# A change to a kernel

A Trainium2 kernel in raw Bass. Each change is traced through the code before it is run; then its result is given, and at the end why.

## The inputs

From the reference program:

~~~python
kernel_name = 'mk_xattn_ffn_d2_seqx_r8_d462a8'
~~~

The reference program's inputs, by name, type and shape:

~~~text
x: float32 [16, 128, 128]
ctx_1024: float32 [16, 128, 128]
L0_xattn_WQ: float32 [128, 128]
L0_xattn_WK: float32 [128, 128]
L0_xattn_WV: float32 [128, 128]
L0_xattn_WO: float32 [128, 128]
L0_xattn_bO: float32 [128]
L0_ffn_rw1: float32 [128, 128]
L0_ffn_rb1: float32 [128]
L0_ffn_rw2: float32 [128, 8]
L0_ffn_rb2: float32 [8]
L0_ffn_ew1: float32 [8, 128, 256]
L0_ffn_eb1: float32 [8, 256]
L0_ffn_ew2: float32 [8, 256, 128]
L0_ffn_eb2: float32 [8, 128]
L1_xattn_Wq: float32 [128, 128]
L1_xattn_bq: float32 [128]
L1_xattn_Wk: float32 [128, 128]
L1_xattn_bk: float32 [128]
L1_xattn_Wv: float32 [128, 128]
L1_xattn_bv: float32 [128]
L1_xattn_Wo: float32 [128, 128]
L1_xattn_bo: float32 [128]
L1_ffn_sim_matrix: float32 [128, 16]
L1_ffn_gates: float32 [16]
L1_ffn_q_proj: float32 [16, 128, 128]
L1_ffn_k_proj: float32 [16, 128, 128]
L1_ffn_v_proj: float32 [16, 128, 128]
L1_ffn_o_proj: float32 [16, 128, 128]
~~~

## The kernel

This version passes the check below. Parts that the changes do not touch are left out, as marked.

~~~python
import concourse.bass as bass
from concourse import mybir
from contextlib import ExitStack
import numpy as np
F32, F32R, BF16, U32 = mybir.dt.float32, mybir.dt.float32r, mybir.dt.bfloat16, mybir.dt.uint32
ALU = mybir.AluOpType
ACT = mybir.ActivationFunctionType
# ... lines 8 to 13 stand in the diff
E0, H0 = 8, 256
HC = H0 // 128
E1 = 16
G, GT = 4, 4
GW = GT * S
EPS = 1e-5
TINY = 1e-24
SCALE = HD ** -0.5
SCALE1 = D ** -0.5
def r2(ap):
    return ap.bitcast(F32)
class Core:
# ... lines 26 to 34 stand in the diff
        return one
    def phase(self, build, a):
        self.sems = []
        self.phases += 1
        PASSED.append(self.sem(f"passed{self.phases}"))
        build(self.nc, self, a)
        self.nc.clear_and_free_semaphores(self.sems)
        self.nc.all_engine_barrier()
def chain(eng, sem):
    count = [0]
    def link(ins):
        count[0] += 1
        ins.then_inc(sem, 1)
        eng.wait_ge(sem, count[0])
    return link
PASSED = []
def stand(eng, sem, value):
    eng.wait_ge(sem, value)
    eng.sem_inc(PASSED[-1], 1)
def setup(nc, k, a):
    sb, sem = k.sb, k.sem
    k.ident = sb("ident", [128, 128])
# ... lines 57 to 65 left out
    k.rope = sb("rope", [128, 2, HD])
    k.wq, k.wkv, k.wo, k.bq, k.bkv, k.bo = [], [], [], [], [], []
# ... lines 68 to 77 left out
    k.bkv = sb("bkv", [128, 256])
# ... lines 79 to 99 left out
    s_load, s_pool, s_c = sem("setup_load"), sem("setup_pool"), sem("setup_dve")
    s_sq, s_n2, s_n2c, s_rn, s_e = (sem(n) for n in ("sim_sq_r", "sim_n2", "sim_n2c", "sim_rn", "gate_exp"))
# ... lines 102 to 105 left out
    with nc.Block() as block:
        @block.sync
        def _(sp):
# ... lines 109 to 112 left out
        def _(pool):
# ... lines 114 to 118 left out
            pool.tensor_tensor(nrm[:, 1, :], nrm[:, 0, :], k.mhalf[:, 0:E1], ALU.pow).then_inc(s_rn, 1)
        @block.vector
        def _(dve):
# ... lines 122 to 127 left out
            link(dve.tensor_copy(k.sel0[:], raws[:, 0:E0 * 128]))
            link(dve.tensor_copy(k.sel1[:], raws[:, E0 * 128:]))
            dve.wait_ge(s_n2, 1)
            dve.tensor_scalar(nrm[:, 0, :], k.bank[0][:, 0:E1], TINY, None, ALU.max).then_inc(s_n2c, 1)
# ... lines 132 to 134 left out
            link(dve.tensor_scalar(k.sig[:], k.sig[:], 1.0, None, ALU.add))
            link(dve.reciprocal(k.sig[:], k.sig[:]))
        @block.scalar
        def _(act):
            act.wait_ge(s_load, 16 * len(loads))
            act.activation(k.sig[:], k.gates[:], ACT.Exp, scale=-1.0).then_inc(s_e, 1)
        @block.tensor
        def _(pe):
            pe.wait_ge(s_pool, 3)
            pe.wait_ge(s_sq, 1)
            pe.matmul(k.bank[0][:, 0:E1], k.ones[:], sq[:], start=True, stop=True).then_inc(s_n2, 1)
# ... lines 146 to 185 stand in the diff
        def _(pool):
            for n in range(2):
                pool.memset(r2(k.kpad[n][:]), 0.0).then_inc(s_z, 1)
                pool.memset(r2(k.qpad[n][:]), 0.0).then_inc(s_z, 1)
                pool.memset(k.vaug[n][:], 0.0).then_inc(s_z, 1)
            pool.wait_ge(s_z, 6)
            for n in range(2):
                pool.memset(r2(k.kpad[n][:, :, NEGMAX:NEGMAX + 2]), 1.0).then_inc(s_z, 1)
                pool.memset(k.vaug[n][:, :, HD], 1.0).then_inc(s_z, 1)
            pool.wait_ge(s_z, 10)
        @block.vector
        def _(dve):
# ... lines 198 to 204 stand in the diff
    sem = lambda s: k.sem(f"L{n}_{s}")
    (xn_r, kv_r, kvc_r, xt_r, xtc_r, q_r, qc_r, kpad_r, ktr_r, kd_r, qpad_r, qtr_r, q1_r, vaug_r,
     s_r, max_r, slot_r, rez_r, q2tr_r, q2_r, st_r, exp_r, prob_r, pv_r, pvc_r, otr_r, on_r, ot_r, otc_r, op_r,
     res_r, var_r, rstd_r, kspin_r, khi_r, qspin_r, qhi_r, den_r, slot0_r, stat_r, bias_r, bo_r, qbias_r) = map(sem, (
        "xn", "kv", "kv_copied", "xT", "xT_copied", "q", "q_copied", "kpad", "k_turned", "kd",
# ... lines 210 to 230 stand in the diff
        @block.sync
        def _(sp):
            def load_ctx(b, par):
                if not early(b):
                    stand(sp, kv_r, b - 1)
                sp.dma_start(k.ctxc[:, par, :], ctxT[:, bass.ds(b * S, S)]).then_inc(ctx_in[par], 16)
            def apart(dst, src, done):
# ... lines 238 to 252 stand in the diff
                        sp.wait_ge(st_r, QUADS * (b - 1))
                    apart(k.q2exp[par], k.q2[par], q2exp_r[par])
            load_ctx(0, 0)
# ... lines 256 to 263 stand in the diff
                    stand(pool, kvc_r, p + 1)
                    src = k.kvraw[:, pp, 0:D]
                    if rope:
                        pool.tensor_tensor(src, src, k.bkv[:, 0:D], ALU.add).then_inc(bias_r, 1)
# ... lines 268 to 294 stand in the diff
        def _(act):
            def exps(s, quads):
                for q in quads:
                    act.wait_ge(st_r, QUADS * s + q + 1)
# ... lines 299 to 306 stand in the diff
                    if not early(p):
                        act.wait_ge(kpad_r, 2 * (p - 1))
                        act.wait_ge(vaug_r, p - 1)
                    act.activation(k.kvraw[:, pp, :], IN[:, 0:256], ACT.Copy).then_inc(kvc_r, 1)
# ... lines 311 to 346 stand in the diff
                        act.wait_ge(s_r, QUADS * (p - 1))
                    act.activation(k.q1[pp][:], TQ[:], ACT.Copy).then_inc(q1_r, 1)
# ... lines 349 to 356 stand in the diff
                    dve.reciprocal(k.rden[:, par, :], pv[:, :, HD]).then_inc(den_r, 1)
                    dve.wait_ge(den_r, t + 1)
                    if not early(t):
                        dve.wait_ge(ot_r, t - 1)
# ... lines 361 to 371 stand in the diff
                    dve.tensor_copy(slot[:, :, 0], k.negm[:, par, :]).then_inc(slot0_r, 1)
                    dve.wait_ge(slot0_r, b + 1)
                    dve.tensor_tensor(slot[:, :, 1], k.negm[:, par, :], r2(slot[:, :, 0]), ALU.subtract)\
                       .then_inc(slot_r, 1)
                if isin(p):
                    dve.wait_ge(qc_r, p + 1)
                    if not early(p):
                        dve.wait_ge(rez_r, p - 1)
                    src = k.qraw[:, pp, :]
                    if rope:
                        dve.tensor_tensor(src, src, k.bq[:], ALU.add).then_inc(qbias_r, 1)
                        dve.wait_ge(qbias_r, p + 1)
# ... lines 384 to 390 stand in the diff
                    xt = tile_of(k.x, t)
                    dve.tensor_tensor(xt, IN[:, 128:256], xt, ALU.add).then_inc(res_r, 1)
            norm(dve, k, 0, 0, k.xn[:, 0, :], stat_r, var_r, rstd_r, xn_r, None, 0)
# ... lines 394 to 401 stand in the diff
                            pe.wait_ge(max_r, QUADS * b + q - 1)
                        if n == 0:
                            pe.matmul(SC[q % 2][:], k.identb[:], k.mask_qk[:], start=True, stop=False,
                                      skip_group_check=True)
                        pe.matmul(SC[q % 2][:], k.q1[par][:, q, :], k.kexp[par][:, q, :, :], start=n == 1,
                                  stop=True, skip_group_check=n == 0).then_inc(s_r, 1)
                def pass2(quads):
# ... lines 409 to 426 stand in the diff
                        pe.wait_ge(qc_r, p)
                    if not early(t, 1):
                        pe.wait_ge(res_r, t)
# ... lines 430 to 470 stand in the diff
                        pe.wait_ge(kd_r, p + 1)
# ... lines 472 to 480 stand in the diff
                        pe.wait_ge(on_r, t + 1)
                    turn(pe, TQ, k.qpad[pp], k.identr, qtr_r)
            steps(pe, step)
def turn(pe, bank, pad, identr, done):
    for q in range(QUADS):
        mm = pe.matmul(bank[:, q * S:q * S + S], pad[:, PER * q:PER * q + PER, :], identr[:], start=True, stop=True)
    mm.then_inc(done, 1)
def split(eng, pad, src, hi, lo, first, count, done):
    s3 = src.rearrange("p (h d) -> p h d", d=HD)
    at = lambda n: pad[:, :, n * HD:n * HD + HD]
    eng.tensor_copy(at(hi[0]), s3).then_inc(first, 1)
    stand(eng, first, count + 1)
    eng.tensor_copy(at(hi[1]), r2(at(hi[0]))).then_inc(done, 1)
    eng.tensor_tensor(at(lo), s3, r2(at(hi[0])), ALU.subtract).then_inc(done, 1)
def spin(eng, k, src, which, sem, count):
    t1, t2 = k.rt[:, which, 0, :], k.rt[:, which, 1, :]
    v = lambda x: x.rearrange("p (h d) -> p h d", d=HD)
    half = HD // 2
    cos = k.rope[:, 0:1, :].broadcast_to([128, H, HD])
    sin = k.rope[:, 1:2, :]
    eng.tensor_tensor(v(t1), v(src), cos, ALU.mult).then_inc(sem, 1)
    eng.tensor_tensor(v(t2)[:, :, 0:half], v(src)[:, :, half:HD], sin[:, :, 0:half].broadcast_to([128, H, half]),
                      ALU.mult).then_inc(sem, 1)
    eng.tensor_tensor(v(t2)[:, :, half:HD], v(src)[:, :, 0:half], sin[:, :, half:HD].broadcast_to([128, H, half]),
                      ALU.mult).then_inc(sem, 1)
    eng.wait_ge(sem, count + 3)
    eng.tensor_tensor(t1, t1, t2, ALU.add).then_inc(sem, 1)
    stand(eng, sem, count + 4)
    return t1
def tile_of(t, b):
    return t[:, b, :] if isinstance(b, int) else t[:, bass.ds(b, 1), :].rearrange("p a d -> p (a d)")
def rstd(pool, k, b, par, var_r, rstd_r):
    stand(pool, var_r, b + 1)
# ... lines 514 to 529 stand in the diff
        "stat", "var", "rstd", "t", "kept", "tT", "tT_copied", "hr", "hr_silu", "logits", "logits_out", "copied"))
    E = E1 if n else E0
    def early(b, by=2):
        return isinstance(b, int) and b < by
    def steps(eng, step):
        for b in range(2):
            step(b, b)
        with eng.Fori(1, B // 2) as i:
            for par in range(2):
                step(i * 2 + par, par)
    with nc.Block() as block:
        @block.gpsimd
        def _(pool):
            def step(b, par):
                rstd(pool, k, b, par, var_r, rstd_r)
                if n:
                    pool.tensor_copy(tile_of(k.var, b), k.mv[:, par, 1:2]).then_inc(kept_r, 1)
                    stand(pool, ttc_r, b + 1)
                    pool.tensor_copy(tile_of(k.tT, b), k.xnT[:, par, :]).then_inc(copied_r, 1)
                else:
                    pool.wait_ge(t_r, b + 1)
                    pool.tensor_tensor(tile_of(k.x, b), tile_of(k.x, b), k.xn[:, par, :], ALU.add).then_inc(kept_r, 1)
            steps(pool, step)
        @block.vector
        def _(dve):
            def logits_out(b, par):
                dve.wait_ge(lg_r, b + 1)
                dve.tensor_copy(tile_of(k.lg[n], b), LGB[par][:, 0:E]).then_inc(lgc_r, 1)
            def step(b, par):
                if not early(b):
                    dve.wait_ge(kept_r, b - 1)
                norm(dve, k, b, par, k.xn[:, par, :], stat_r, var_r, rstd_r, t_r, tt_r, b - 1)
                if not early(b, 1):
                    logits_out(b - 1, 1 - par)
# ... lines 564 to 566 left out
        def _(act):
            def step(b, par):
                act.wait_ge(tt_r, b + 1)
                if not early(b):
                    act.wait_ge(lg_r, b - 1)
                    if n:
                        act.wait_ge(copied_r, b - 1)
                act.activation(k.xnT[:, par, :], TRB[:, 0:S], ACT.Copy).then_inc(ttc_r, 1)
                if not n:
                    act.activation(tile_of(k.tT, b), TRB[:, 0:S], ACT.Copy).then_inc(copied_r, 1)
                    act.wait_ge(hr_r, b + 1)
                    act.activation(k.ot[:, par, :], HRB[:, 0:S], ACT.Silu, bias=k.rb1[:]).then_inc(hrc_r, 1)
            steps(act, step)
        @block.tensor
        def _(pe):
            def step(b, par):
                pe.wait_ge(t_r, b + 1)
                if not early(b, 1):
                    pe.wait_ge(ttc_r if n else copied_r, b)
                pe.transpose(TRB[:, 0:S], k.xn[:, par, :], k.ident[:]).then_inc(tt_r, 1)
                pe.wait_ge(ttc_r, b + 1)
                if n:
                    if not early(b):
                        pe.wait_ge(lgc_r, b - 1)
                    pe.matmul(LGB[par][:, 0:E], k.xnT[:, par, :], k.sn[:], start=True, stop=True).then_inc(lg_r, 1)
                    return
                if not early(b, 1):
                    pe.wait_ge(hrc_r, b)
                pe.matmul(HRB[:, 0:S], k.rw1[:], k.xnT[:, par, :], start=True, stop=True).then_inc(hr_r, 1)
                pe.wait_ge(hrc_r, b + 1)
                if not early(b):
                    pe.wait_ge(lgc_r, b - 1)
                pe.matmul(LGB[par][:, 0:E], k.ot[:, par, :], k.rw2[:], start=True, stop=False)
                pe.matmul(LGB[par][:, 0:E], k.ones_row[:], k.rb2[:], start=False, stop=True).then_inc(lg_r, 1)
            steps(pe, step)
def routing(nc, k, n):
    sem = lambda s: k.sem(f"R{n}_{s}")
    E = E1 if n else E0
    lg, ex, sel, tmp, mx, idx = k.lg[n], k.ex[:, :, 0:E], k.sel[:, :, 0:E], k.tmp[:, :, 0:E], k.mx, k.idx
    chain_v, chain_p, for_pool, pooled, for_exp, exped, wpad_r, turned, out_r = map(sem, (
        "dve", "pool", "for_pool", "pooled", "for_exp", "exped", "wpad", "turned", "wT"))
    wide = lambda x: x.unsqueeze(2).broadcast_to([128, B, E])
    with nc.Block() as block:
        @block.gpsimd
        def _(pool):
# ... lines 612 to 623 left out
        def _(dve):
# ... lines 625 to 645 left out
            dve.tensor_tensor(ex, lg[:], wide(top), ALU.subtract).then_inc(for_exp, 1)
# ... lines 647 to 652 left out
            dve.tensor_tensor(k.wpad[:, :, E:2 * E], ex, r2(k.wpad[:, :, 0:E]), ALU.subtract).then_inc(wpad_r, 1)
        @block.scalar
        def _(act):
            act.wait_ge(for_exp, 1)
            act.activation(ex, ex, ACT.Exp).then_inc(exped, 1)
            for g in range(G):
                act.wait_ge(turned, g + 1)
                act.activation(k.wT[:, g * GW:(g + 1) * GW], k.bank[g][:], ACT.Copy).then_inc(out_r, 1)
        @block.tensor
        def _(pe):
            pe.wait_ge(wpad_r, 1)
            for g in range(G):
                for t in range(GT):
                    mm = pe.matmul(k.bank[g][:, t * S:t * S + S], k.wpad[:, g * GT + t, :], k.identr[:],
# ... lines 667 to 669 left out
def experts0(nc, k):
    sem = lambda s: k.sem(f"X0_{s}")
    WB, U, Y, T = k.bank[0:2], k.bank[2:4], k.bank[4], k.bank[5]
    wb_r, u_r, silu_r, hw_r, down_r, y_r, yc_r, yt_r, res_r = map(sem, (
        "wB", "up", "silu", "hw", "down", "y", "y_copied", "yT", "residual"))
    N = E0 * HC
    with nc.Block() as block:
        @block.vector
        def _(dve):
# ... lines 679 to 692 left out
        def _(act):
# ... lines 694 to 704 left out
        def _(pe):
            pe.sem_inc(down_r, CREDIT)
            with pe.Fori(0, G) as g:
                tT = k.tT[:, bass.ds(g * GT, GT), :]
                wT = k.wT[:, bass.ds(g * GW, GW)]
                def down(e):
                    for c in range(HC):
                        v = HC * e + c
                        pe.wait_ge(hw_r, g * N + v + 1 + CREDIT)
                        mm = pe.matmul(Y[:], k.ew2[:, e, c, :], k.hw[c][:], start=False, stop=v == N - 1)
# ... lines 715 to 717 left out
                for e in range(E0):
                    pe.wait_ge(hw_r, g * N + HC * e - 2 + CREDIT)
                    pe.matmul(WB[e % 2][:], k.sel0[:, e, :], wT, start=True, stop=True).then_inc(wb_r, 1)
# ... lines 721 to 731 left out
                for t in range(GT):
                    mm = pe.transpose(T[:, t * S:t * S + S], k.yT[:, t * S:t * S + S], k.ident[:])
                mm.then_inc(yt_r, 1)
def experts1(nc, k, a):
    sem = lambda s: k.sem(f"X1_{s}")
    QKV, WB, A, M, O = k.bank[0:3], k.bank[3:5], k.bank[5], k.bank[6], k.bank[7]
    (wb_r, z_r, used_r, qkv_r, qkvc_r, s_r, max_r, nms_r, exp_r, sum_r, p_r, pt_r, ptc_r, vn_r, vnc_r, o_r, oc_r,
     oT_r, oTc_r, out_r, put_r, sent_r) = map(sem, (
        "wB", "z", "z_used", "qkv", "qkv_copied", "scores", "max", "neg_max", "exp", "sum", "probs", "probsT",
        "probsT_copied", "v_turned", "v_copied", "o", "o_copied", "outT", "outT_copied", "out", "out_put", "sent"))
    N = 2 * E1
    with nc.Block() as block:
        @block.sync
        def _(sp):
            with sp.Fori(0, G) as g:
                stand(sp, put_r, g + 1)
                sp.dma_start(a["out"][:, bass.ds(g * GT, GT), :], k.x[:, bass.ds(g * GT, GT), :]).then_inc(sent_r, 16)
            sp.wait_ge(sent_r, 16 * G)
        @block.vector
        def _(dve):
            dve.sem_inc(z_r, CREDIT)
            dve.sem_inc(max_r, CREDIT)
            with dve.Fori(0, G) as g:
                def scaled(src, first):
                    for e in range(E1):
# ... lines 757 to 759 left out
                        dve.tensor_tensor(k.hw[v % 2][:], src, WB[v % 2][:], ALU.mult).then_inc(z_r, 1)
                scaled(k.tT[:, bass.ds(g * GT, GT), :].rearrange("p t s -> p (t s)"), 0)
                dve.wait_ge(s_r, g + 1)
                dve.tensor_reduce(k.nm4[:, 0:GT], A[:].rearrange("p (t s) -> p t s", s=S), AX.X, ALU.max,
                                  negate=True).then_inc(max_r, 1)
                dve.wait_ge(max_r, g + 1 + CREDIT)
                dve.tensor_scalar(k.nm4[:, 0:GT], k.nm4[:, 0:GT], SCALE1, None, ALU.mult).then_inc(nms_r, 1)
                dve.wait_ge(exp_r, GT * (g + 1))
                dve.reciprocal(k.nm4[:, 2 * GT:3 * GT], k.nm4[:, GT:2 * GT]).then_inc(sum_r, 1)
# ... lines 769 to 773 left out
                dve.tensor_copy(k.oT[:], A[:]).then_inc(oc_r, 1)
# ... lines 775 to 778 left out
                dve.tensor_tensor(xg, A[:].rearrange("p (t d) -> p t d", d=D), xg, ALU.add).then_inc(put_r, 1)
        @block.scalar
        def _(act):
            with act.Fori(0, G) as g:
                act.wait_ge(qkv_r, g + 1)
                for n in range(3):
                    act.activation(k.qkv[n][:], QKV[n][:], ACT.Copy).then_inc(qkvc_r, 1)
                act.wait_ge(vn_r, g + 1)
                act.activation(k.hs[1][:], M[:], ACT.Copy).then_inc(vnc_r, 1)
                act.wait_ge(nms_r, g + 1)
                for t in range(GT):
                    act.activation(k.hs[0][:, t * S:t * S + S], A[:, t * S:t * S + S], ACT.Exp, scale=SCALE1,
                                   bias=k.nm4[:, t:t + 1], accum_out=k.nm4[:, GT + t:GT + t + 1]).then_inc(exp_r, 1)
                act.wait_ge(pt_r, g + 1)
                act.activation(k.yT[:], M[:], ACT.Copy).then_inc(ptc_r, 1)
                act.wait_ge(oT_r, g + 1)
                act.activation(k.yT[:], O[:], ACT.Copy).then_inc(oTc_r, 1)
        @block.tensor
        def _(pe):
            pe.sem_inc(used_r, CREDIT)
            with pe.Fori(0, G) as g:
                wT = k.wT[:, bass.ds(g * GW, GW)]
                tile = lambda x, t: x[:, t * S:t * S + S]
                def weights(v):
                    pe.wait_ge(z_r, g * N + v - 2 + CREDIT)
                    pe.matmul(WB[v % 2][:], k.sel1[:, v % E1, :], wT, start=True, stop=True).then_inc(wb_r, 1)
                def experts(first, banks, projs):
                    weights(first)
                    for e in range(E1):
# ... lines 808 to 810 left out
                        for bank, proj in zip(banks, projs):
                            mm = pe.matmul(bank[:], proj[:, e, :], k.hw[(first + e) % 2][:], start=e == 0, stop=e == E1 - 1)
                        mm.then_inc(used_r, 1)
                experts(0, QKV, k.p1[0:3])
                pe.wait_ge(used_r, g * N + E1 + CREDIT)
                pe.sem_inc(qkv_r, 1)
                pe.wait_ge(qkvc_r, 3 * (g + 1))
                for t in range(GT):
                    mm = pe.matmul(tile(A, t), tile(k.qkv[0], t), tile(k.qkv[1], t), start=True, stop=True)
                mm.then_inc(s_r, 1)
                for t in range(GT):
                    mm = pe.transpose(tile(M, t), tile(k.qkv[2], t), k.ident[:])
                mm.then_inc(vn_r, 1)
                pe.wait_ge(p_r, g + 1)
                pe.wait_ge(vnc_r, g + 1)
                for t in range(GT):
                    mm = pe.transpose(tile(M, t), tile(k.hs[0], t), k.ident[:])
                mm.then_inc(pt_r, 1)
                pe.wait_ge(ptc_r, g + 1)
                for t in range(GT):
                    mm = pe.matmul(tile(A, t), tile(k.hs[1], t), tile(k.yT, t), start=True, stop=True)
                mm.then_inc(o_r, 1)
# ... lines 833 to 836 left out
                for t in range(GT):
                    mm = pe.transpose(tile(A, t), tile(k.yT, t), k.ident[:])
                mm.then_inc(out_r, 1)
def store(nc, k, a):
    s_out = k.sem("out")
    with nc.Block() as block:
        @block.sync
        def _(sp):
# ... lines 845 to 848 left out
          [lambda nc, k, a: attention(nc, k, a, 1)],
          [lambda nc, k, a: normed_tiles(nc, k, 1), lambda nc, k, a: routing(nc, k, 1),
           lambda nc, k, a: experts1(nc, k, a)]]
PHASES = sum(STAGES, [])
def program(nc, a):
    with ExitStack() as ctx:
        k = Core(nc, ctx)
        k.phase(setup, a)
        for p in PHASES:
# ... lines 858 to 863 stand in the diff
    o = {"x": i["x"].transpose(1, 0, 2), "ctxT": i["ctx_1024"].transpose(2, 0, 1).reshape(D, B * S)}
    for n, (q, kk, v, w, bo) in enumerate((("L0_xattn_WQ", "L0_xattn_WK", "L0_xattn_WV", "L0_xattn_WO", "L0_xattn_bO"),
                                    ("L1_xattn_Wq", "L1_xattn_Wk", "L1_xattn_Wv", "L1_xattn_Wo", "L1_xattn_bo"))):
        o |= {f"wqT{n}": i[q].T, f"wkT{n}": i[kk].T, f"wvT{n}": i[v].T, f"woT{n}": i[w].T, f"bo{n}": i[bo].reshape(D)}
    o |= {"bq": i["L1_xattn_bq"].reshape(D), "bk": i["L1_xattn_bk"].reshape(D), "bv": i["L1_xattn_bv"].reshape(D)}
    for n in ("rw1", "rb1", "rw2", "ew1", "eb1", "ew2", "eb2"):
        o[n] = i["L0_ffn_" + n]
    o["rb2"] = i["L0_ffn_rb2"].reshape(1, E0)
    o["rb1"] = o["rb1"].reshape(D, 1)
    o["ew1"] = o["ew1"].transpose(1, 0, 2)
    o["eb1"] = o["eb1"].reshape(E0, HC, 128).transpose(2, 0, 1)
    o["ew2"] = o["ew2"].reshape(E0, HC, 128, D).transpose(2, 0, 1, 3)
# ... lines 876 to 879 left out
    o["c_iota"] = np.tile(np.arange(E1, dtype=np.float32), (128, 1))
    ang = 2.0 * np.outer(np.arange(S), 1.0 / 10000.0 ** (np.arange(0, HD, 2) / HD))
# ... lines 882 to 885 left out
    sel = []
# ... lines 887 to 904 left out
~~~

## The check

Each version is built for the chip and then run in the instruction-level simulator with its race detector on. The run must end, and the outputs must be finite and agree with the reference within bounds. A version can fail by a data race, a semaphore race, a deadlock, NaN or inf, wrong values, a read of memory that it has not written, or a refusal by the build. The simulator fills memory that was never written with NaN and refuses most reads of bytes that still belong to an earlier tile.

## Change 1, to the kernel above

~~~diff
--- before.py
+++ after.py
@@ -8,6 +8,7 @@
 AX = mybir.AxisListType
 B, S, D = 16, 128, 128
 H, HD = 16, 8
+KD = 4
 QUADS, PER = 4, 4
 SLOTS = 32
 NEGMAX = 24
@@ -26,9 +27,14 @@
     def __init__(self, nc, ctx):
         self.nc, self.ctx, self.phases = nc, ctx, 0
         self.bank = [ctx.enter_context(nc.psum_tensor(f"bank{i}", [128, 512], F32)) for i in range(8)]
+        self.rooms = ctx.enter_context(ExitStack())
         self.x = self.sb("x_res", [128, B, D])
     def sb(self, name, shape, dt=F32):
         return self.ctx.enter_context(self.nc.sbuf_tensor(name, shape, dt))
+    def room(self):
+        self.rooms.close()
+        return lambda name, shape, dt=F32: self.rooms.enter_context(
+            self.nc.sbuf_tensor(f"{name}_{self.phases}", shape, dt))
     def sem(self, name):
         one = self.nc.alloc_semaphore(name=name)
         self.sems.append(one)
@@ -146,40 +152,17 @@
     passing.close()
     k.xn = sb("xn", [128, 2, D])
     k.xnT = sb("xnT", [128, 2, S])
-    k.ctxc = sb("ctxc", [128, 2, S])
     k.stat = sb("stat", [128, 2, 6])
     k.mv = sb("mv", [128, 2, 2])
     k.rstd = sb("rstd", [128, 2, 1])
-    k.qraw = sb("qraw", [128, 2, D])
-    k.kvraw = sb("kvraw", [128, 2, 2 * D])
-    k.pve = sb("pve", [128, 2, QUADS * S])
-    k.rt = sb("rope_tmp", [128, 2, 2, D])
     k.kpad = [sb(f"kpad{n}", [128, H, SLOTS], F32R) for n in range(2)]
     k.qpad = [sb(f"qpad{n}", [128, H, SLOTS], F32R) for n in range(2)]
-    k.kd = [sb(f"kd{n}", [128, QUADS, S], F32R) for n in range(2)]
-    k.q1 = [sb(f"q1{n}", [128, QUADS, S], F32R) for n in range(2)]
-    k.q2 = [sb(f"q2{n}", [128, QUADS, S], F32R) for n in range(2)]
     k.kexp = [sb(f"kexp{n}", [128, QUADS, PER, S], F32R) for n in range(2)]
     k.q2exp = [sb(f"q2exp{n}", [128, QUADS, PER, S], F32R) for n in range(2)]
     k.vaug = [sb(f"vaug{n}", [128, H, SLOTS]) for n in range(2)]
-    k.pt = [sb(f"pt{n}", [128, PER, S]) for n in range(QUADS)]
-    k.negm = sb("negm", [128, 2, H])
-    k.rden = sb("rden", [128, 2, H])
     k.on = sb("on", [128, 2, D])
     k.ot = sb("ot", [128, 2, S])
-    k.tT = sb("tT", [128, B, S])
-    k.wT = sb("wT", [128, B * S], F32R)
-    k.wpad = sb("wpad", [128, B, 128], F32R)
-    k.lg = [sb("logits0", [128, B, E0]), sb("logits1", [128, B, E1])]
-    k.ex, k.sel, k.tmp = (sb(s, [128, B, E1]) for s in ("ex", "chosen", "tmp"))
-    k.mx, k.idx = sb("mx", [128, B, 8]), sb("idx", [128, B, 8], U32)
-    k.rn = sb("rn", [128, 2, B])
     k.var = sb("var", [128, B, 1])
-    k.hs = [sb(f"hs{n}", [128, GW]) for n in range(2)]
-    k.hw = [sb(f"hw{n}", [128, GW]) for n in range(2)]
-    k.yT, k.oT = sb("yT", [128, GW]), sb("oT", [128, GW])
-    k.qkv = [sb(f"qkv{n}", [128, GW]) for n in range(3)]
-    k.nm4 = sb("nm4", [128, 3 * GT])
     s_z = sem("zeroed")
     with nc.Block() as block:
         @block.gpsimd
@@ -198,7 +181,35 @@
             for n in range(2):
                 dve.memset(r2(k.kexp[n][:]), 0.0)
                 dve.memset(r2(k.q2exp[n][:]), 0.0)
+def attention_room(k):
+    sb = k.room()
+    k.ctxc = sb("ctxc", [128, 2, S])
+    k.qraw = sb("qraw", [128, 2, D])
+    k.kvraw = sb("kvraw", [128, 2, 2 * D])
+    k.pve = sb("pve", [128, 2, QUADS * S])
+    k.rt = sb("rope_tmp", [128, 2, 2, D])
+    k.kd = [sb(f"kd{n}", [128, QUADS, S], F32R) for n in range(KD)]
+    k.q1 = [sb(f"q1{n}", [128, QUADS, S], F32R) for n in range(2)]
+    k.q2 = [sb(f"q2{n}", [128, QUADS, S], F32R) for n in range(2)]
+    k.pt = [sb(f"pt{n}", [128, PER, S]) for n in range(QUADS)]
+    k.negm = sb("negm", [128, 2, H])
+    k.rden = sb("rden", [128, 2, H])
+def ffn_room(k):
+    sb = k.room()
+    k.tT = sb("tT", [128, B, S])
+    k.wT = sb("wT", [128, B * S], F32R)
+    k.wpad = sb("wpad", [128, B, 128], F32R)
+    k.lg = [sb("logits0", [128, B, E0]), sb("logits1", [128, B, E1])]
+    k.ex, k.sel, k.tmp = (sb(s, [128, B, E1]) for s in ("ex", "chosen", "tmp"))
+    k.mx, k.idx = sb("mx", [128, B, 8]), sb("idx", [128, B, 8], U32)
+    k.rn = sb("rn", [128, 2, B])
+    k.hs = [sb(f"hs{n}", [128, GW]) for n in range(2)]
+    k.hw = [sb(f"hw{n}", [128, GW]) for n in range(2)]
+    k.yT, k.oT = sb("yT", [128, GW]), sb("oT", [128, GW])
+    k.qkv = [sb(f"qkv{n}", [128, GW]) for n in range(3)]
+    k.nm4 = sb("nm4", [128, 3 * GT])
 def attention(nc, k, a, n):
+    attention_room(k)
     rope = n == 1
     ctxT = a["ctxT"]
     IN, TK, TQ, SC, ST, PV = k.bank[0], k.bank[1], k.bank[2], k.bank[3:5], k.bank[5:7], k.bank[7]
@@ -210,21 +221,21 @@
         "qpad", "q_turned", "q1", "vaug", "scores", "max", "slots", "rezeroed", "q2_turned", "q2",
         "scoresT", "exp", "probs", "pv", "pv_copied", "pv_turned", "o", "oT", "oT_copied", "outproj",
         "residual", "var", "rstd", "k_spun", "k_high", "q_spun", "q_high", "den", "slot0", "stat", "k_bias", "x_bias", "q_bias"))
+    kexp_r = [sem(f"kexp{m}") for m in range(2)]
     ctx_in = [sem(f"ctx_in{m}") for m in range(2)]
-    kexp_r = [sem(f"kexp{m}") for m in range(2)]
     q2exp_r = [sem(f"q2exp{m}") for m in range(2)]
     if n:
         prob_r = exp_r
     def early(b, by=2):
         return isinstance(b, int) and b < by
     def steps(eng, step):
-        for b in range(-1, 6):
-            step(b, b % 2)
-        with eng.Fori(3, B // 2 - 1) as i:
-            for par in range(2):
-                step(i * 2 + par, par)
-        for b in range(B - 2, B + 2):
-            step(b, b % 2)
+        for b in range(-1, KD):
+            step(b, b % KD)
+        with eng.Fori(1, B // KD - 1) as i:
+            for m in range(KD):
+                step(i * KD + m, m)
+        for b in range(B - KD, B + 2):
+            step(b, b % KD)
     def isin(b):
         return not isinstance(b, int) or 0 <= b < B
     with nc.Block() as block:
@@ -238,15 +249,15 @@
                 for j in range(PER):
                     rows = slice(SLOTS * j, SLOTS * (j + 1))
                     sp.dma_start(r2(dst[rows, :, j, :]), r2(src[rows, :, :])).then_inc(done, 16)
-            def step(b, par):
-                p, pp = b + 1, 1 - par
+            def step(b, m):
+                par, p, pp = m % 2, b + 1, 1 - m % 2
                 if isin(b + 2):
                     load_ctx(b + 2, par)
                 if isin(p):
                     stand(sp, kd_r, p + 1)
                     if not early(p):
                         sp.wait_ge(s_r, QUADS * (p - 1))
-                    apart(k.kexp[pp], k.kd[pp], kexp_r[pp])
+                    apart(k.kexp[pp], k.kd[(m + 1) % KD], kexp_r[pp])
                 if isin(b):
                     stand(sp, q2_r, b + 1)
                     if not early(b):
@@ -256,8 +267,13 @@
             steps(sp, step)
         @block.gpsimd
         def _(pool):
-            def step(b, par):
-                p, pp, s = b + 1, 1 - par, b - 1
+            def step(b, m):
+                par, p, pp, s = m % 2, b + 1, 1 - m % 2, b - 1
+                if isin(p + 1):
+                    rstd(pool, k, p + 1, par, var_r, rstd_r)
+                if isin(s):
+                    stand(pool, q2tr_r, s + 1)
+                    pool.memset(r2(k.qpad[pp][:, :, NEGMAX:NEGMAX + 2]), 0.0).then_inc(rez_r, 1)
                 if isin(p):
                     if not early(p):
                         stand(pool, ktr_r, p - 1)
@@ -268,27 +284,22 @@
                         pool.wait_ge(bias_r, p + 1)
                         src = spin(pool, k, src, 0, kspin_r, 4 * p)
                     split(pool, k.kpad[pp], src, (0, 2), 1, khi_r, p, kpad_r)
-                if isin(p + 1):
-                    rstd(pool, k, p + 1, par, var_r, rstd_r)
+                if isin(b):
+                    if not early(b):
+                        stand(pool, pv_r, QUADS * (b - 1))
+                    heads = lambda t: t.rearrange("p (h d) -> p h d", d=HD)
+                    v = heads(k.kvraw[:, par, D:2 * D])
+                    if rope:
+                        pool.tensor_tensor(k.vaug[par][:, :, 0:HD], v, heads(k.bkv[:, D:2 * D]), ALU.add).then_inc(vaug_r, 1)
+                    else:
+                        pool.tensor_copy(k.vaug[par][:, :, 0:HD], v).then_inc(vaug_r, 1)
+                    pool.wait_ge(xn_r, b + 1)
+                    pool.tensor_tensor(tile_of(k.x, b), tile_of(k.x, b), k.bo[n][:], ALU.add).then_inc(bo_r, 1)
                 if isin(s) and n == 0:
                     for q in range(QUADS):
                         stand(pool, exp_r, QUADS * s + q + 1)
                         pool.affine_select(out=k.pt[q][:], in_=k.pt[q][:], compare_op=ALU.is_ge, fill=0.0, base=0,
                                            pattern=[[0, PER], [1, S]], channel_multiplier=-1).then_inc(prob_r, 1)
-                if isin(p):
-                    if not early(p):
-                        stand(pool, pv_r, QUADS * (p - 1))
-                    heads = lambda t: t.rearrange("p (h d) -> p h d", d=HD)
-                    v = heads(k.kvraw[:, pp, D:2 * D])
-                    if rope:
-                        pool.tensor_tensor(k.vaug[pp][:, :, 0:HD], v, heads(k.bkv[:, D:2 * D]), ALU.add).then_inc(vaug_r, 1)
-                    else:
-                        pool.tensor_copy(k.vaug[pp][:, :, 0:HD], v).then_inc(vaug_r, 1)
-                if isin(b):
-                    pool.wait_ge(xn_r, b + 1)
-                    pool.tensor_tensor(tile_of(k.x, b), tile_of(k.x, b), k.bo[n][:], ALU.add).then_inc(bo_r, 1)
-                    stand(pool, q2tr_r, b + 1)
-                    pool.memset(r2(k.qpad[par][:, :, NEGMAX:NEGMAX + 2]), 0.0).then_inc(rez_r, 1)
             rstd(pool, k, 0, 0, var_r, rstd_r)
             steps(pool, step)
         @block.scalar
@@ -299,8 +310,8 @@
                     if not early(s, 1):
                         act.wait_ge(pv_r, QUADS * (s - 1) + q + 1)
                     act.activation(k.pt[q][:], ST[q % 2][:], ACT.Exp, scale=SCALE).then_inc(exp_r, 1)
-            def step(b, par):
-                p, pp, s, t = b + 1, 1 - par, b - 1, b - 2
+            def step(b, m):
+                par, p, pp, s, t = m % 2, b + 1, 1 - m % 2, b - 1, b - 2
                 if isin(p):
                     act.wait_ge(kv_r, p + 1)
                     act.wait_ge(xt_r, p + 1)
@@ -311,36 +322,35 @@
                     if not early(p):
                         act.wait_ge(q_r, p - 1)
                     act.activation(k.xnT[:, pp, :], IN[:, 384:512], ACT.Copy).then_inc(xtc_r, 1)
-                if isin(s):
-                    exps(s, (0, 1))
+                if isin(t):
+                    act.wait_ge(pv_r, QUADS * (t + 1))
+                    if not early(t):
+                        act.wait_ge(otr_r, t - 1)
+                    act.activation(k.pve[:, par, :], PV[:], ACT.Copy).then_inc(pvc_r, 1)
                 if isin(p):
                     act.wait_ge(q_r, p + 1)
                     if not early(p):
                         act.wait_ge(qpad_r, 2 * (p - 1))
                     act.activation(k.qraw[:, pp, :], IN[:, 256:384], ACT.Copy).then_inc(qc_r, 1)
+                    act.wait_ge(ktr_r, p + 1)
+                    if not early(p, KD):
+                        act.wait_ge(st_r, QUADS * (p - KD + 1))
+                        act.wait_ge(kexp_r[pp], 32 * (p - pp))
+                    act.activation(k.kd[(m + 1) % KD][:], TK[:], ACT.Copy).then_inc(kd_r, 1)
                 if isin(s):
-                    exps(s, (2, 3))
-                if isin(p):
-                    act.wait_ge(ktr_r, p + 1)
-                    if not early(p):
-                        act.wait_ge(kexp_r[pp], 32 * (p - pp))
-                        act.wait_ge(st_r, QUADS * (p - 1))
-                    act.activation(k.kd[pp][:], TK[:], ACT.Copy).then_inc(kd_r, 1)
+                    exps(s, (0, 1))
                 if isin(t):
                     act.wait_ge(ot_r, t + 1)
                     if not early(t):
                         act.wait_ge(op_r, t - 1)
                     act.activation(k.ot[:, par, :], IN[:, 0:128], ACT.Copy).then_inc(otc_r, 1)
+                if isin(s):
+                    exps(s, (2, 3))
                 if isin(b):
                     act.wait_ge(q2tr_r, b + 1)
                     if not early(b):
                         act.wait_ge(q2exp_r[par], 32 * (b - par))
                     act.activation(k.q2[par][:], TK[:], ACT.Copy).then_inc(q2_r, 1)
-                if isin(s):
-                    act.wait_ge(pv_r, QUADS * (s + 1))
-                    if not early(s):
-                        act.wait_ge(otr_r, s - 1)
-                    act.activation(k.pve[:, pp, :], PV[:], ACT.Copy).then_inc(pvc_r, 1)
                 if isin(p):
                     act.wait_ge(qtr_r, p + 1)
                     if not early(p):
@@ -349,8 +359,18 @@
             steps(act, step)
         @block.vector
         def _(dve):
-            def step(b, par):
-                p, pp, t = b + 1, 1 - par, b - 2
+            def maxima(b, par, quads):
+                for q in quads:
+                    dve.wait_ge(s_r, QUADS * b + q + 1)
+                    dve.tensor_reduce(k.negm[:, par, PER * q:PER * q + PER],
+                                      SC[q % 2][:].rearrange("p (h s) -> p h s", s=S), AX.X, ALU.max,
+                                      negate=True).then_inc(max_r, 1)
+            def step(b, m):
+                par, p, pp, t = m % 2, b + 1, 1 - m % 2, b - 2
+                if isin(p + 1):
+                    moments(dve, k, p + 1, par, stat_r, var_r)
+                if isin(b):
+                    maxima(b, par, (0, 1))
                 if isin(t):
                     dve.wait_ge(otr_r, t + 1)
                     pv = TQ[:].rearrange("p (h d) -> p h d", d=SLOTS)
@@ -361,11 +381,7 @@
                     dve.tensor_tensor(k.on[:, par, :].rearrange("p (h d) -> p h d", d=HD), pv[:, :, 0:HD],
                                       k.rden[:, par, :].unsqueeze(2).broadcast_to([128, H, HD]), ALU.mult).then_inc(on_r, 1)
                 if isin(b):
-                    for q in range(QUADS):
-                        dve.wait_ge(s_r, QUADS * b + q + 1)
-                        dve.tensor_reduce(k.negm[:, par, PER * q:PER * q + PER],
-                                          SC[q % 2][:].rearrange("p (h s) -> p h s", s=S), AX.X, ALU.max,
-                                          negate=True).then_inc(max_r, 1)
+                    maxima(b, par, (2, 3))
                     dve.wait_ge(max_r, QUADS * (b + 1))
                     dve.wait_ge(qtr_r, b + 1)
                     slot = k.qpad[par][:, :, NEGMAX:NEGMAX + 2]
@@ -384,7 +400,7 @@
                         src = spin(dve, k, src, 1, qspin_r, 4 * p)
                     split(dve, k.qpad[pp], src, (0, 1), 2, qhi_r, p, qpad_r)
                 if isin(p + 1):
-                    norm(dve, k, p + 1, par, k.xn[:, par, :], stat_r, var_r, rstd_r, xn_r, xt_r, b + 1)
+                    normed(dve, k, p + 1, par, k.xn[:, par, :], rstd_r, xn_r, xt_r, b + 1)
                 if isin(t):
                     dve.wait_ge(op_r, t + 1)
                     dve.wait_ge(bo_r, t + 1)
@@ -394,8 +410,8 @@
             steps(dve, step)
         @block.tensor
         def _(pe):
-            def step(b, par):
-                p, pp, s, t = b + 1, 1 - par, b - 1, b - 2
+            def step(b, m):
+                par, p, pp, s, t = m % 2, b + 1, 1 - m % 2, b - 1, b - 2
                 def pass1(quads):
                     for q in quads:
                         if not early(QUADS * b + q):
@@ -409,18 +425,8 @@
                     for q in quads:
                         if not early(QUADS * s + q):
                             pe.wait_ge(exp_r, QUADS * s + q - 1)
-                        pe.matmul(ST[q % 2][:], k.kd[pp][:, q, :], k.q2exp[pp][:, q, :, :], start=True,
+                        pe.matmul(ST[q % 2][:], k.kd[(m - 1) % KD][:, q, :], k.q2exp[pp][:, q, :, :], start=True,
                                   stop=True).then_inc(st_r, 1)
-                if isin(s):
-                    pe.wait_ge(q2exp_r[pp], 32 * (s - pp) + 64)
-                    pass2((0, 1))
-                if isin(t):
-                    pe.wait_ge(pvc_r, t + 1)
-                    if isin(b):
-                        pe.wait_ge(q1_r, b + 1)
-                    for q in range(QUADS):
-                        mm = pe.transpose(TQ[:, q * S:q * S + S], k.pve[:, par, q * S:q * S + S], k.ident[:])
-                    mm.then_inc(otr_r, 1)
                 if isin(p):
                     pe.wait_ge(ctx_in[pp], 8 * (p - pp) + 16)
                     if not early(p, 1):
@@ -430,41 +436,53 @@
                     pe.matmul(IN[:, 0:256], k.ctxc[:, pp, :], k.wkv[n][:], start=True, stop=True).then_inc(kv_r, 1)
                     pe.wait_ge(xn_r, p + 1)
                     pe.transpose(IN[:, 384:512], k.xn[:, pp, :], k.ident[:]).then_inc(xt_r, 1)
+                if isin(t):
+                    pe.wait_ge(vaug_r, t + 1)
+                    if not early(t, 1):
+                        pe.wait_ge(pvc_r, t)
+                    for q in range(QUADS):
+                        pe.wait_ge(prob_r, QUADS * t + q + 1)
+                        for j in range(PER):
+                            mm = pe.matmul(PV[SLOTS * j:SLOTS * (j + 1), q * S:q * S + S],
+                                           k.vaug[par][:, PER * q + j, :], k.pt[q][:, j, :], start=True, stop=True)
+                        mm.then_inc(pv_r, 1)
                 if isin(b):
                     pe.wait_ge(kexp_r[par], 32 * (b - par) + 64)
                     pe.wait_ge(q1_r, b + 1)
                     pass1((0, 1))
-                if isin(s):
-                    pass2((2, 3))
-                if isin(b):
-                    pass1((2, 3))
                 if isin(p):
                     pe.wait_ge(kvc_r, p + 1)
                     pe.wait_ge(xtc_r, p + 1)
                     pe.matmul(IN[:, 256:384], k.xnT[:, pp, :], k.wq[n][:], start=True, stop=True).then_inc(q_r, 1)
+                if isin(t):
+                    pe.wait_ge(pvc_r, t + 1)
+                    if isin(b):
+                        pe.wait_ge(q1_r, b + 1)
+                    for q in range(QUADS):
+                        mm = pe.transpose(TQ[:, q * S:q * S + S], k.pve[:, par, q * S:q * S + S], k.ident[:])
+                    mm.then_inc(otr_r, 1)
+                if isin(p):
                     pe.wait_ge(kpad_r, 2 * (p + 1))
-                    if isin(b):
-                        pass
-                    if not early(p, 1) and isin(s):
+                    if isin(s):
                         pe.wait_ge(q2_r, s + 1)
                     turn(pe, TK, k.kpad[pp], k.identr, ktr_r)
+                if isin(b):
+                    pass1((2, 3))
                 if isin(s):
-                    pe.wait_ge(vaug_r, s + 1)
-                    if not early(s, 1):
-                        pe.wait_ge(pvc_r, s)
-                    for q in range(QUADS):
-                        pe.wait_ge(prob_r, QUADS * s + q + 1)
-                        for j in range(PER):
-                            mm = pe.matmul(PV[SLOTS * j:SLOTS * (j + 1), q * S:q * S + S],
-                                           k.vaug[pp][:, PER * q + j, :], k.pt[q][:, j, :], start=True, stop=True)
-                        mm.then_inc(pv_r, 1)
+                    pe.wait_ge(q2exp_r[pp], 32 * (s - pp) + 64)
+                    pass2((0, 1))
                 if isin(t):
                     pe.wait_ge(on_r, t + 1)
                     if isin(p):
                         pe.wait_ge(qc_r, p + 1)
-                    elif isin(t - 1):
+                    elif not early(t, 1):
                         pe.wait_ge(res_r, t)
                     pe.transpose(IN[:, 0:128], k.on[:, par, :], k.ident[:]).then_inc(ot_r, 1)
+                if isin(s):
+                    pass2((2, 3))
+                if isin(t):
+                    pe.wait_ge(otc_r, t + 1)
+                    pe.matmul(IN[:, 128:256], k.ot[:, par, :], k.wo[n][:], start=True, stop=True).then_inc(op_r, 1)
                 if isin(b):
                     pe.wait_ge(slot_r, b + 1)
                     if isin(p):
@@ -472,9 +490,6 @@
                     elif isin(s):
                         pe.wait_ge(q2_r, s + 1)
                     turn(pe, TK, k.qpad[par], k.identr, q2tr_r)
-                if isin(t):
-                    pe.wait_ge(otc_r, t + 1)
-                    pe.matmul(IN[:, 128:256], k.ot[:, par, :], k.wo[n][:], start=True, stop=True).then_inc(op_r, 1)
                 if isin(p):
                     pe.wait_ge(qpad_r, 2 * (p + 1))
                     if isin(t):
@@ -514,16 +529,21 @@
     pool.tensor_scalar(k.rstd[:, par, :], k.mv[:, par, 1:2], EPS, None, ALU.add).then_inc(rstd_r, 1)
     pool.wait_ge(rstd_r, 2 * b + 1)
     pool.tensor_tensor(k.rstd[:, par, :], k.rstd[:, par, :], k.mhalf[:, 0:1], ALU.pow).then_inc(rstd_r, 1)
-def norm(dve, k, b, par, out, stat_r, var_r, rstd_r, xn_r, used, used_at):
+def moments(dve, k, b, par, stat_r, var_r):
     dve.bn_stats(k.stat[:, par, :], tile_of(k.x, b)).then_inc(stat_r, 1)
     stand(dve, stat_r, b + 1)
     dve.bn_aggr(k.mv[:, par, :], k.stat[:, par, :]).then_inc(var_r, 1)
+def normed(dve, k, b, par, out, rstd_r, xn_r, used, used_at):
     dve.wait_ge(rstd_r, 2 * (b + 1))
     if used is not None and not (isinstance(b, int) and b < 2):
         dve.wait_ge(used, used_at)
     dve.tensor_scalar(out, tile_of(k.x, b), k.mv[:, par, 0:1], k.rstd[:, par, :],
                       ALU.subtract, ALU.mult).then_inc(xn_r, 1)
+def norm(dve, k, b, par, out, stat_r, var_r, rstd_r, xn_r, used, used_at):
+    moments(dve, k, b, par, stat_r, var_r)
+    normed(dve, k, b, par, out, rstd_r, xn_r, used, used_at)
 def normed_tiles(nc, k, n):
+    ffn_room(k)
     sem = lambda s: k.sem(f"N{n}_{s}")
     TRB, HRB, LGB = k.bank[0], k.bank[1], k.bank[2:4]
     (stat_r, var_r, rstd_r, t_r, kept_r, tt_r, ttc_r, hr_r, hrc_r, lg_r, lgc_r, copied_r) = map(sem, (
@@ -858,6 +878,7 @@
             k.phase(p, a)
         if PHASES[-1] is not STAGES[-1][-1]:
             k.phase(store, a)
+        k.rooms.close()
 def host(inputs):
     f = lambda x: np.ascontiguousarray(np.asarray(x))
     i = {n: np.asarray(v) for n, v in inputs.items()}
~~~

### Trace

**Step 1. Hunks in order.**
- `KD = 4` is new.
- `Core` gains `rooms` and `room()`, which frees the previous room and names each tensor with the phase number.
- `setup` loses most of the attention-only and ffn-only tensors. `attention_room` and `ffn_room` now make them, and `kd` grows to 4 buffers.
- `steps` unrolls by 4 and passes `m`.
- SP: the source of the `kexp` copy becomes `kd[(m + 1) % KD]`.
- Pool: `rstd` comes first, the rezero serves tile s, vaug serves tile b, and the selects come last.
- ACT: reordered. The `pve` copy serves tile t, and the `kd` copy waits on `st_r` for p-KD.
- DVE: `maxima` is split in two, and `norm` is split into `moments` early and `normed` late.
- PE: PV serves tile t, and nearly every block is reordered.
- `norm` becomes two functions, `normed_tiles` opens the ffn room, and `program` closes the rooms.

**Step 2. Loop coverage.** `range(-1, KD)` gives b=-1..3, `Fori(1, B // KD - 1)` gives i=1,2 and so b=4..11, and the tail gives 12..17. The old form, with `Fori(3, 7)` ahead of 14, shows that the end is exclusive. All of -1..17 is met once. For b=-1, m=3, so par=1 and pp=0. Since KD is even, `m % 2` is the parity of b everywhere.

**Step 3. The rooms.** Which bytes might be used before being written?
- `q1`, `q2` and `kd` are written whole by ACT copies of full banks. `pve` copies PV, whose four 32-row strips and four column blocks are all written by matmul.
- `kexp`, `q2exp`, `kpad`, `qpad` and `vaug` depend on setup's memsets, and they stay permanent, as do `ot`, `xn`, `xnT` and `var`.
- `tT`, `lg`, `wT` and `wpad` live across normed_tiles, routing and experts; only `normed_tiles` reopens the room.
- Names differ through `self.phases`, and `all_engine_barrier` stands between phases.
- The zeroing of `wpad` beyond 2E is not among setup's printed memsets. It would be in routing's omitted Pool lines, so whether it runs for both n cannot be read here.
- Space falls, since the two groups now share bytes against 4 KiB more of `kd`.

**Step 4. The `kd` ring.** Does slot p%4 get overwritten too soon? ACT waits `st_r >= QUADS * (p - KD + 1)`. At p=4 that is 4, all of tile 0's pass2, and slot 0 held tile 0. It also waits `kexp_r[pp] >= 32 * (p - pp)`, at p=4 128, meaning tiles 0 and 2 have been copied. For p<4 each slot is fresh. Pass2 reads `kd[(m - 1) % KD]`, the slot of s=b-1. At m=0 this is slot 3, right for s=3.

Can a DMA of a later tile satisfy a `kexp_r` wait? The copies for p wait `s_r` of p-2's pass1, which waited for all 64 increments of p-2. Only one tile's group is in flight per semaphore, as the Trainium skill's DMA page requires for shared semaphores.

**Step 5. Bank IN.** PE writes kv and xT after `qc_r >= p` and `res_r >= t`. ACT reads only after both `kv_r` and `xt_r`. The q matmul waits `kvc_r` and `xtc_r`, the on transpose waits `qc_r >= p + 1`, the output projection waits `otc_r`, and DVE reads after `op_r`. At b=15 there is no p, and `elif not early(t, 1)` waits `res_r >= 13`, covering t-1=12. Every PE write is separated from the preceding reader, as the PSUM page's collision rule demands.

**Step 6. Bank TK.** The k turn waits `q2_r >= s + 1`, and the q2 turn waits `kd_r >= p + 1`. At b=0 s is outside, so the turn for p=1 has no TK wait of its own. However, pass1(0,1) just before it waited `kexp_r[0] >= 64`, and those DMAs follow SP's stand on `kd_r >= 1`. ACT's read is therefore finished. At b=15 the `elif` waits `q2_r >= 15`.

**Step 7. Banks TQ, PV, SC and ST.** The `pve` transposes into TQ wait `q1_r >= b + 1`; q's turn waits `on_r >= t + 1`. At b=16 and 17 there is no q1 wait, but the last TQ reader was DVE for t-1, and the on transpose of the previous step waited for it. For b=0 and 1 pass1's `q1_r` wait protects TQ. PV waits `pvc_r >= t`, then ACT copies after `pv_r >= 4(t+1)`. SC keeps `max_r` and ST keeps `exp_r`.

**Step 8. PV moved to tile t.** `pt[q]` is rewritten for s by `exps` after `pv_r >= QUADS * (s - 1) + q + 1`, which is tile t's PV of the same step, early on PE. `vaug[par]` for b waits `pv_r >= QUADS * (b - 1)`, so tile b-2 is read out. Its input `kvraw[par]` was copied a step earlier, and Pool already stood on `kvc_r` for it. ACT overwrites `kvraw[pp]` only after `vaug_r >= p - 1` and `kpad_r >= 2(p-1)`. Close.

**Step 9. Rezero moved.** Pool clears `qpad[pp]` for s after `q2tr_r >= s + 1`. DVE's split for p waits `rez_r >= p - 1`, that is b, and s+1=b. At p=2, s=0 gives count 1, as needed. Through tile 15, cleared at b=16, both pads end zeroed for the second attention.

**Step 10. `moments` early.** Could `bn_aggr` for tile b+2 overwrite `mv[par]` while `normed` of tile b still reads it? In step b-1 DVE waited `qc_r` for tile b, which follows that tile's xT and so `xn_r >= b + 1`. The read is complete. Pool's bias add touches x[b], whereas `moments` reads x[b+2]. Pool rewrites `rstd[par]` only after the new `var_r`, so it is ordered as well.

**Step 11. Cycles.** One middle step, b=5:
- PE does kv(6), PV(3), pass1(5) first half and q(6); ACT supplies kvc, xtc and pvc(3).
- PE transposes tile 3. The k turn needs kpad(6), whose Pool chain needs var(7), given at once by DVE's first block, q2tr(4) from step 4, and kvc(6).
- pass1's second half needs DVE's first maxima, which precede DVE's wait on otr(3).
- pass2(4) needs q2exp(4), queued on SP in step 4.
- ACT's kd(6) follows ktr(6); exps(4) first half follows pass2's first half; ot(3) follows the on transpose; then the second exps.
- slot(5), q2, then qpad(6) and q1 close the step. The qpad split needs rez(4), which depends only on step 4 and, through Pool's `rstd` ahead of it, on var(7) from DVE's first block.

No wait points to a later position that depends on it. In step -1 the initial `norm` and `rstd` supply tile 0. At b=16 exps(15) wait for PV(14), issued in that step; b=17 issues PV(15).

**Step 12. Weighing.** Nothing found in the printed lines fails. The riskiest new access is the fresh `wpad` in the second ffn room, whose clearing is unprinted. Among printed accesses it is the `kd` ring's reuse, closed by `act.wait_ge(st_r, QUADS * (p - KD + 1))`. The forecast is a pass.

Verdict before the run: it passes the check (chance of passing: 88 in 100).

### Result

The version passed the check.

## Why change 1 passed

A near version was refused by the build:

~~~text
AssertionError: ran out of SBUF while allocating tensor qkv2 (dt.float32[128, 512]); need 2048B, have 256B (base=229088, top=229344)
  line 865, in program: k.phase(setup, a)
  line 41, in phase: build(self.nc, self, a)
  line 182, in setup: k.qkv = [sb(f"qkv{n}", [128, GW]) for n in range(3)]
  line 32, in sb: return self.ctx.enter_context(self.nc.sbuf_tensor(name, shape, dt))
~~~

From that version to this one (the hunks that bear on the fault; one other is left out):

~~~diff
--- before.py
+++ after.py
@@ -28,7 +28,12 @@
         self.nc, self.ctx, self.phases = nc, ctx, 0
         self.bank = [ctx.enter_context(nc.psum_tensor(f"bank{i}", [128, 512], F32)) for i in range(8)]
+        self.rooms = ctx.enter_context(ExitStack())
         self.x = self.sb("x_res", [128, B, D])
     def sb(self, name, shape, dt=F32):
         return self.ctx.enter_context(self.nc.sbuf_tensor(name, shape, dt))
+    def room(self):
+        self.rooms.close()
+        return lambda name, shape, dt=F32: self.rooms.enter_context(
+            self.nc.sbuf_tensor(f"{name}_{self.phases}", shape, dt))
     def sem(self, name):
         one = self.nc.alloc_semaphore(name=name)
@@ -148,38 +153,15 @@
     k.xn = sb("xn", [128, 2, D])
     k.xnT = sb("xnT", [128, 2, S])
-    k.ctxc = sb("ctxc", [128, 2, S])
     k.stat = sb("stat", [128, 2, 6])
     k.mv = sb("mv", [128, 2, 2])
     k.rstd = sb("rstd", [128, 2, 1])
-    k.qraw = sb("qraw", [128, 2, D])
-    k.kvraw = sb("kvraw", [128, 2, 2 * D])
-    k.pve = sb("pve", [128, 2, QUADS * S])
-    k.rt = sb("rope_tmp", [128, 2, 2, D])
     k.kpad = [sb(f"kpad{n}", [128, H, SLOTS], F32R) for n in range(2)]
     k.qpad = [sb(f"qpad{n}", [128, H, SLOTS], F32R) for n in range(2)]
-    k.kd = [sb(f"kd{n}", [128, QUADS, S], F32R) for n in range(KD)]
-    k.q1 = [sb(f"q1{n}", [128, QUADS, S], F32R) for n in range(2)]
-    k.q2 = [sb(f"q2{n}", [128, QUADS, S], F32R) for n in range(2)]
     k.kexp = [sb(f"kexp{n}", [128, QUADS, PER, S], F32R) for n in range(2)]
     k.q2exp = [sb(f"q2exp{n}", [128, QUADS, PER, S], F32R) for n in range(2)]
     k.vaug = [sb(f"vaug{n}", [128, H, SLOTS]) for n in range(2)]
-    k.pt = [sb(f"pt{n}", [128, PER, S]) for n in range(QUADS)]
-    k.negm = sb("negm", [128, 2, H])
-    k.rden = sb("rden", [128, 2, H])
     k.on = sb("on", [128, 2, D])
     k.ot = sb("ot", [128, 2, S])
-    k.tT = sb("tT", [128, B, S])
-    k.wT = sb("wT", [128, B * S], F32R)
-    k.wpad = sb("wpad", [128, B, 128], F32R)
-    k.lg = [sb("logits0", [128, B, E0]), sb("logits1", [128, B, E1])]
-    k.ex, k.sel, k.tmp = (sb(s, [128, B, E1]) for s in ("ex", "chosen", "tmp"))
-    k.mx, k.idx = sb("mx", [128, B, 8]), sb("idx", [128, B, 8], U32)
-    k.rn = sb("rn", [128, 2, B])
     k.var = sb("var", [128, B, 1])
-    k.hs = [sb(f"hs{n}", [128, GW]) for n in range(2)]
-    k.hw = [sb(f"hw{n}", [128, GW]) for n in range(2)]
-    k.yT, k.oT = sb("yT", [128, GW]), sb("oT", [128, GW])
-    k.qkv = [sb(f"qkv{n}", [128, GW]) for n in range(3)]
-    k.nm4 = sb("nm4", [128, 3 * GT])
     s_z = sem("zeroed")
     with nc.Block() as block:
@@ -200,5 +182,33 @@
                 dve.memset(r2(k.kexp[n][:]), 0.0)
                 dve.memset(r2(k.q2exp[n][:]), 0.0)
+def attention_room(k):
+    sb = k.room()
+    k.ctxc = sb("ctxc", [128, 2, S])
+    k.qraw = sb("qraw", [128, 2, D])
+    k.kvraw = sb("kvraw", [128, 2, 2 * D])
+    k.pve = sb("pve", [128, 2, QUADS * S])
+    k.rt = sb("rope_tmp", [128, 2, 2, D])
+    k.kd = [sb(f"kd{n}", [128, QUADS, S], F32R) for n in range(KD)]
+    k.q1 = [sb(f"q1{n}", [128, QUADS, S], F32R) for n in range(2)]
+    k.q2 = [sb(f"q2{n}", [128, QUADS, S], F32R) for n in range(2)]
+    k.pt = [sb(f"pt{n}", [128, PER, S]) for n in range(QUADS)]
+    k.negm = sb("negm", [128, 2, H])
+    k.rden = sb("rden", [128, 2, H])
+def ffn_room(k):
+    sb = k.room()
+    k.tT = sb("tT", [128, B, S])
+    k.wT = sb("wT", [128, B * S], F32R)
+    k.wpad = sb("wpad", [128, B, 128], F32R)
+    k.lg = [sb("logits0", [128, B, E0]), sb("logits1", [128, B, E1])]
+    k.ex, k.sel, k.tmp = (sb(s, [128, B, E1]) for s in ("ex", "chosen", "tmp"))
+    k.mx, k.idx = sb("mx", [128, B, 8]), sb("idx", [128, B, 8], U32)
+    k.rn = sb("rn", [128, 2, B])
+    k.hs = [sb(f"hs{n}", [128, GW]) for n in range(2)]
+    k.hw = [sb(f"hw{n}", [128, GW]) for n in range(2)]
+    k.yT, k.oT = sb("yT", [128, GW]), sb("oT", [128, GW])
+    k.qkv = [sb(f"qkv{n}", [128, GW]) for n in range(3)]
+    k.nm4 = sb("nm4", [128, 3 * GT])
 def attention(nc, k, a, n):
+    attention_room(k)
     rope = n == 1
     ctxT = a["ctxT"]
@@ -534,4 +544,5 @@
     normed(dve, k, b, par, out, rstd_r, xn_r, used, used_at)
 def normed_tiles(nc, k, n):
+    ffn_room(k)
     sem = lambda s: k.sem(f"N{n}_{s}")
     TRB, HRB, LGB = k.bank[0], k.bank[1], k.bank[2:4]
~~~

The easiest place to break was SBUF space. `KD = 4` adds two `kd` buffers of 2048 B, 4096 B per partition. With every tensor allocated in `setup`, the near version stopped at `qkv2`: "need 2048B, have 256B". `nm4` (48 B) was still to come, so it was 1840 B short; without the added 4096 B it would have had 2256 B to spare.

This version moves two groups into `room()`, whose `self.rooms.close()` frees the previous group before the next is allocated. By the printed shapes the attention group is 35072 B and the ffn group 48816 B. The peak therefore holds the larger group instead of both, 35072 B less. The rule that decides is the allocator's limit, shown by the message. Its top of 229344 is an end address, just under the SBUF page's 224 KiB active; the page's roughly 208 KiB usable is what is left of that after the DMA-descriptor scratch.

Sharing bytes is sound because the groups live in different phases with `self.nc.all_engine_barrier()` between them, and because PE has waited for all of SP's DMAs on `ctxc`, `kd` and `q2` (`ctx_in`, `kexp_r`, `q2exp_r`) inside the phase. Buffers that rely on `setup`'s memsets (`kpad`, `qpad`, `vaug`, `kexp`, `q2exp`) stay permanent.

Inside attention, the wider ring is kept by `act.wait_ge(st_r, QUADS * (p - KD + 1))`: at p=4 it waits for 4, all of tile 0's pass2, before slot 0 is rewritten.

The trace in hindsight. The forecast was right. Step 3 decided the space question with "Space falls", setting the shared bytes against 4 KiB of `kd`; it formed no total, so it did not see that without rooms the build is 1840 B short. Steps 4 to 11 closed the ring, banks and waits, and their counts hold when recounted.

One clause is loose and holds only for the ffn room, in step 3: "only `normed_tiles` reopens the room". `attention_room` calls `k.room()` too, at the start of each attention phase; the ffn tensors are not used across that point.

Step 3 and the riskiest access in step 12 rested on left-out routing lines for the clearing of `wpad`. The pass settles that doubt in the simulator: no unwritten read was reported. A run on a chip: not run.

To carry over. When a change adds buffers to a nearly full SBUF and recovers space by letting phase-local groups share bytes, add up the permanent tensors and the larger group against the limit. Then check that a barrier separates the phases, that every DMA on the shared bytes has been waited for before it, and that anything relying on one-time memsets stays outside the shared bytes.
